# A change to a kernel

A Trainium2 kernel in raw Bass. Each change is traced through the code before it is run; then its result is given, and at the end why.

## The inputs

From the reference program:

~~~python
kernel_name = 'mk_xattn_ffn_d1_seqx_r8_6cfca1'
~~~

The reference program's inputs, by name, type and shape:

~~~text
x: float32 [16, 128, 256]
ctx_2048: float32 [16, 128, 256]
L0_xattn_gamma: float32 []
L0_ffn_Wg: float32 [2, 256]
L0_ffn_W0a: float32 [512, 256]
L0_ffn_b0a: float32 [512]
L0_ffn_W0b: float32 [256, 512]
L0_ffn_b0b: float32 [256]
L0_ffn_W1a: float32 [512, 256]
L0_ffn_b1a: float32 [512]
L0_ffn_W1b: float32 [256, 512]
L0_ffn_b1b: float32 [256]
~~~

## The kernel

This version passes the check below.

~~~python
from contextlib import ExitStack
import concourse.bass as bass
from concourse import mybir
F32 = mybir.dt.float32
F32R = mybir.dt.float32r
BF16 = mybir.dt.bfloat16
ACT = mybir.ActivationFunctionType
ALU = mybir.AluOpType
AX = mybir.AxisListType
B, C, L = 16, 128, 256
HEADS = 8
DH = C // HEADS
LC = L // 128
EXPERTS = 2
HID = 2 * L
HM = HID // 128
UNITS = EXPERTS * HM
EPS = 1e-5
SCALE = float(DH) ** -0.5
PAIRS = HEADS // 2
SLOTS = B * PAIRS
Q_PART = (1, 1, 0)
K_PART = (2, 3, 2)
STEP = 4
ROWS = DH * STEP
HIGH_ROW, LOW_ROW = ROWS - 1, ROWS - 1 - STEP
STACK = HIGH_ROW
LAST = B // 2 - 1
LEAD = 7
AHEAD = 4
EARLY = {3: -4}
READY = 3
WIDE = range(0, 4)
SPIN_FIRST = 28
SPIN = {-7: 3, -6: 3, -5: 3, -4: 4, -3: 3, -2: 3, -1: 3, 0: 3, 1: 3, 2: 3, 3: 3, 4: 3, 6: 3, 7: 3, 9: 3, 10: 3, 11: 3}
QK = 3
XV = 4
X1 = 6
def build(nc, qkin, xvin, w1, w2, b1, b2, wg, gamma, out):
    with ExitStack() as stack:
        def sb(name, shape, dt=F32):
            return stack.enter_context(nc.sbuf_tensor(name, shape, dt))
        def pb(name, shape, dt=F32):
            return stack.enter_context(nc.psum_tensor(name, shape, dt))
        def sem(name):
            return stack.enter_context(nc.semaphore(name))
        qk = sb("qk", [128, QK, 2, L])
        parts = sb("parts", [128, 2, 4, L], F32R)
        qkst = sb("qkst", [128, 4, PAIRS, 2, L], F32R)
        zeros = sb("zeros", [HEADS, L])
        xv = sb("xv", [128, XV, 2, L])
        vt = sb("vt", [128, 2, LC * HEADS, 32])
        w1t = sb("w1t", [128, LC, EXPERTS, HID])
        w1h = sb("w1h", [128, LC, EXPERTS, HID], F32R)
        w1l = sb("w1l", [128, LC, EXPERTS, HID], F32R)
        w2t = sb("w2t", [128, UNITS, L])
        w2h = sb("w2h", [128, UNITS, L], F32R)
        w2l = sb("w2l", [128, UNITS, L], F32R)
        b1t = sb("b1t", [128, UNITS])
        wgb = sb("wgb", [128, EXPERTS, L])
        wgd = sb("wgd", [128, L])
        gam = sb("gam", [128, 1])
        identf = sb("identf", [128, 128])
        onesb = sb("onesb", [128, 128], BF16)
        power = sb("power", [128, 2])
        bias = sb("bias", [128, EXPERTS, L])
        chosen = sb("chosen", [128, EXPERTS, L])
        mv1 = sb("mv1", [128, 2, 16])
        mv2 = sb("mv2", [128, 2, 16])
        nmax = sb("nmax", [128, 2, LC, 2, PAIRS])
        mhigh = sb("mhigh", [HEADS, 2, L], F32R)
        mlow = sb("mlow", [HEADS, 2, L], F32R)
        P = sb("P", [128, 2, PAIRS, 2, LC, L])
        ods = sb("ods", [128, 2, L])
        rden = sb("rden", [128, LC * HEADS])
        attT = sb("attT", [128, LC, C])
        x1 = sb("x1", [128, X1, L])
        xn = sb("xn", [128, 2, L])
        gate_prod = sb("gate_prod", [128, L])
        lead = sb("lead", [128, X1])
        mask = sb("mask", [128, X1, EXPERTS])
        xnTh = sb("xnTh", [128, 2, LC, 2 * C], F32R)
        xnTl = sb("xnTl", [128, 2, LC, 2 * C], F32R)
        hid = sb("hid", [128, UNITS, 2 * C])
        hidH = sb("hidH", [128, UNITS, 2 * C], F32R)
        hidL = sb("hidL", [128, UNITS, 2 * C], F32R)
        yt = sb("yt", [128, 2, L])
        y = sb("y", [128, 2, L])
        smax = pb("smax", [128, 2, LC, L])
        st = pb("st", [128, 2, LC, L])
        od = pb("od", [128, 2 * L])
        ff = pb("ff", [128, 2, 2, 2 * C])
        tr = pb("tr", [128, 2, LC, 128])
        s_qk = [sem(f"s_qk{n}") for n in range(QK)]
        s_xv = [sem(f"s_xv{n}") for n in range(XV)]
        s_w1, s_w2, s_small = sem("s_w1"), sem("s_w2"), sem("s_small")
        s_stk = [sem(f"s_stk{n}") for n in range(4)]
        s_mst = [sem(f"s_mst{n}") for n in range(4)]
        s_st = [sem(f"s_st{n}") for n in range(2)]
        s_const, s_ones, s_zeros, s_bias, s_wgd, s_vones = map(
            sem, ("s_const", "s_ones", "s_zeros", "s_bias", "s_wgd", "s_vones"))
        s_fill = [sem(f"s_fill{n}") for n in range(4)]
        s_stat1, s_aggr1, s_var1, s_rstd1, s_qn = map(sem, ("s_stat1", "s_aggr1", "s_var1", "s_rstd1", "s_qn"))
        s_hi, s_lo, s_q0, s_k0hi, s_k0lo = map(sem, ("s_hi", "s_lo", "s_q0", "s_k0hi", "s_k0lo"))
        s_smax, s_max, s_mT, s_mhi, s_mrow = map(sem, ("s_smax", "s_max", "s_mT", "s_mhi", "s_mrow"))
        s_sc, s_exp, s_vt, s_pv = map(sem, ("s_sc", "s_exp", "s_vt", "s_pv"))
        s_ods, s_odT, s_rden, s_attT, s_aT, s_x1 = map(
            sem, ("s_ods", "s_odT", "s_rden", "s_attT", "s_aT", "s_x1"))
        s_stat2, s_aggr2, s_var2, s_rstd2, s_xn = map(sem, ("s_stat2", "s_aggr2", "s_var2", "s_rstd2", "s_xn"))
        s_lead, s_mask, s_chosen, s_xb = map(sem, ("s_lead", "s_mask", "s_chosen", "s_xb"))
        s_xT, s_xTh, s_xTl, s_w1h, s_w1l = map(sem, ("s_xT", "s_xTh", "s_xTl", "s_w1h", "s_w1l"))
        s_g1, s_hid, s_g2 = sem("s_g1"), sem("s_hid"), sem("s_g2")
        s_hidHg, s_hidHr, s_hidL, s_w2h, s_w2l = map(sem, ("s_hidHg", "s_hidHr", "s_hidL", "s_w2h", "s_w2l"))
        s_lowr, s_lastH, s_lastL, s_lastg = map(sem, ("s_lowr", "s_lastH", "s_lastL", "s_lastg"))
        s_y0, s_y = sem("s_y0"), sem("s_y")
        block = stack.enter_context(nc.Block())
        def prepared(n):
            return [c for c in range(READY, B) if EARLY.get(c, PAIRS * (c - AHEAD) + 1) == n]
        def place(c, places):
            return c % places
        def turn(c, places):
            return c // places + 1
        def second(b, e):
            return od[:, 0:L] if (b, e) == (B - 1, EXPERTS - 1) else ff[:, b % 2, e, :]
        def stack_copy(eng, c, r):
            qp, kp, s = Q_PART[r], K_PART[r], place(c, 4)
            eng.dma_start(qkst[r:128:STEP, s, :, :, :].bitcast(F32),
                          parts[:, c % 2, qp:kp + 1:kp - qp, :].bitcast(F32)).then_inc(s_stk[s], 16)
        def row_copy(eng, c, n):
            row, s = (HIGH_ROW, LOW_ROW)[n], place(c, 4)
            eng.dma_start(qkst[row:row + 65:64, s, :, 0, :].bitcast(F32),
                          (mhigh, mlow)[n][:, c % 2, :].bitcast(F32)).then_inc(s_mst[s], 16)
        def stacked(c):
            return 16 * (len(Q_PART) * turn(c, 4) + turn(c, 4) - 1)
        def fill(eng, s):
            for side in range(2):
                eng.memset(qkst[:, s, :, side, :].bitcast(F32), float(side)).then_inc(s_fill[s], 1)
        @block.sync
        def _(sp):
            def load_qk(c):
                if c >= QK:
                    sp.wait_ge(s_lo, c - QK + 1)
                s = place(c, QK)
                sp.dma_start(qk[:, s, :, :].rearrange("p n l -> p (n l)"), qkin[c]).then_inc(s_qk[s], 16)
            def load_xv(c):
                if c >= XV:
                    sp.wait_ge(s_x1, c - XV + 1)
                sp.dma_start(xv[:, c % XV, :, :].rearrange("p n l -> p (n l)"), xvin[c]).then_inc(s_xv[c % XV], 16)
            def stacks(c):
                s = place(c, 4)
                if c < 4:
                    sp.wait_ge(s_fill[s], 2)
                else:
                    sp.wait_ge(s_zeros, 1)
                    sp.wait_ge(s_sc, PAIRS * (c - 3))
                    sp.dma_start(qkst[LOW_ROW:LOW_ROW + 65:64, s, :, 0, :].bitcast(F32),
                                 zeros[:, :]).then_inc(s_stk[s], 16)
                for r in range(3):
                    sp.wait_ge((s_hi, s_lo, s_lo)[r], c + 1)
                    stack_copy(sp, c, r)
            def max_row(c, n):
                sp.wait_ge((s_mhi, s_mrow)[n], c + 1)
                row_copy(sp, c, n)
            def load_weights(step):
                if step == 0:
                    sp.dma_start(gam[:, :], gamma.partition_broadcast(128)).then_inc(s_small, 16)
                    sp.dma_start(wgb[:, :, :].rearrange("p a c -> p (a c)"), wg.partition_broadcast(128)).then_inc(s_small, 16)
                    sp.dma_start(w1t[:, :, :, :].rearrange("p a e f -> p (a e f)"), w1).then_inc(s_w1, 16)
                if step == 1:
                    sp.dma_start(w2t[:, :, :].rearrange("p u l -> p (u l)"), w2).then_inc(s_w2, 16)
                    sp.dma_start(bias[:, :, :].rearrange("p e l -> p (e l)"), b2.partition_broadcast(128)).then_inc(s_bias, 16)
                    sp.dma_start(b1t[:, :], b1).then_inc(s_bias, 16)
            def store(b):
                sp.wait_ge(s_y, b + 1)
                sp.dma_start(out[b], y[:, b % 2, :]).then_inc(s_st[b % 2], 16)
            sp.dma_start(qk[:, 0, 0, :], qkin[0][:, 0:L]).then_inc(s_q0, 16)
            load_qk(1)
            load_qk(2)
            sp.wait_ge(s_fill[0], 2)
            sp.wait_ge(s_k0hi, 1)
            sp.wait_ge(s_hi, 1)
            stack_copy(sp, 0, 0)
            sp.wait_ge(s_lo, 1)
            stack_copy(sp, 0, 2)
            load_qk(3)
            stacks(1)
            stacks(2)
            load_xv(0)
            load_qk(4)
            max_row(0, 1)
            load_xv(1)
            for b in range(B):
                if b + 5 < B:
                    load_qk(b + 5)
                if b + 3 < B:
                    stacks(b + 3)
                if b + 1 < B:
                    for n in range(2):
                        max_row(b + 1, n)
                if b < 2:
                    load_weights(b)
                if b + 2 < B:
                    load_xv(b + 2)
                if b >= 5:
                    store(b - 5)
            for b in range(B - 5, B):
                store(b)
            for n in range(2):
                sp.wait_ge(s_st[n], 16 * (B // 2))
        @block.gpsimd
        def _(pool):
            def rstd(b, mv, count, s_var, s_rstd):
                pool.wait_ge(s_var, count)
                pool.tensor_tensor(mv[:, b % 2, 11:12], mv[:, b % 2, 10:11], power[:, 0:1], ALU.pow).then_inc(s_rstd, 1)
            def low(c):
                pool.wait_ge(s_hi, c + 1)
                pool.tensor_tensor(parts[:, c % 2, 0:4:3, :], qk[:, place(c, QK), :, :], parts[:, c % 2, 1:3, :],
                                   ALU.subtract).then_inc(s_lo, 1)
            def pad_values(b):
                pool.wait_ge(s_xv[b % XV], 16 * (b // XV + 1))
                if b >= 2:
                    pool.wait_ge(s_pv, b - 1)
                pool.tensor_copy(vt[:, b % 2, :, 0:DH], xv[:, b % XV, 1, :].rearrange("p (h d) -> p h d", d=DH)).then_inc(s_vt, 1)
            def low_hidden(i, e):
                pool.wait_ge((s_hidHg, s_hidHr)[e], i + 1)
                units = slice(e * HM, (e + 1) * HM)
                pool.tensor_tensor(hidL[:, units, :], hid[:, units, :], hidH[:, units, :], ALU.subtract).then_inc(s_hidL, 1)
            def masks(b):
                pool.wait_ge(s_lead, b + 1)
                for e, op in enumerate((ALU.is_ge, ALU.is_lt)):
                    pool.tensor_scalar(mask[:, b % X1, e:e + 1], lead[:, b % X1:b % X1 + 1], 0.0, None,
                                       op).then_inc(s_mask, 1)
            def add_bias(b):
                pool.wait_ge(s_mask, 2 * (b + 1))
                if b == 0:
                    pool.wait_ge(s_bias, 32)
                else:
                    pool.wait_ge(s_xb, EXPERTS * b)
                pool.tensor_tensor(chosen[:, :, :], bias[:, :, :],
                                   mask[:, b % X1, :].unsqueeze(2).to_broadcast([128, EXPERTS, L]), ALU.mult).then_inc(s_chosen, 1)
                pool.wait_ge(s_chosen, b + 1)
                for e in range(EXPERTS):
                    if e:
                        pool.wait_ge(s_xb, EXPERTS * b + e)
                    pool.tensor_tensor(x1[:, b % X1, :], x1[:, b % X1, :], chosen[:, e, :], ALU.add).then_inc(s_xb, 1)
            pool.memset(power[:, :], -0.5).then_inc(s_const, 1)
            fill(pool, 0)
            pool.memset(zeros[:, :], 0.0).then_inc(s_zeros, 1)
            pool.wait_ge(s_const, 1)
            rstd(0, mv1, 1, s_var1, s_rstd1)
            rstd(1, mv1, 2, s_var1, s_rstd1)
            pool.wait_ge(s_k0hi, 1)
            pool.tensor_tensor(parts[:, 0, 3, :], qk[:, 0, 1, :], parts[:, 0, 2, :], ALU.subtract).then_inc(s_k0lo, 1)
            pool.wait_ge(s_hi, 1)
            pool.tensor_tensor(parts[:, 0, 0, :], qk[:, 0, 0, :], parts[:, 0, 1, :], ALU.subtract).then_inc(s_lo, 1)
            low(1)
            rstd(2, mv1, 3, s_var1, s_rstd1)
            pool.memset(identf[:, :], 0.0).then_inc(s_const, 1)
            pool.wait_ge(s_const, 2)
            pool.affine_select(out=identf[:, :], in_=identf[:, :], compare_op=ALU.not_equal, fill=1.0,
                               base=0, pattern=[[-1, 128]], channel_multiplier=1).then_inc(s_const, 1)
            pool.memset(vt[:, :, :, DH:].rearrange("p s h d -> p (s h) d"), 0.0).then_inc(s_vones, 1)
            pool.wait_ge(s_vones, 1)
            pool.memset(vt[:, :, :, DH:DH + 1].rearrange("p s h d -> p (s h) d"), 1.0).then_inc(s_vones, 1)
            pool.wait_ge(s_vones, 2)
            low(2)
            fill(pool, 3)
            for n in range(-LEAD, SLOTS):
                b, j = divmod(n, PAIRS)
                odd = b % 2 == 1
                if j == 0 and b >= 4 and not odd:
                    low_hidden((b - 4) // 2, 1)
                if j == 1 and b >= 3 and odd:
                    low_hidden((b - 3) // 2, 0)
                for c in prepared(n):
                    rstd(c, mv1, c + 1, s_var1, s_rstd1)
                if j == 0 and b >= 2 and not odd:
                    rstd(b - 2, mv2, b - 2 + 1, s_var2, s_rstd2)
                if j == 3 and b >= 2 and not odd:
                    rstd(b - 1, mv2, b - 1 + 1, s_var2, s_rstd2)
                for c in prepared(n - 2 if n > 0 else n) if n else ():
                    low(c)
                if n == -1:
                    pad_values(0)
                if b < 0:
                    continue
                if j == 2 and b + 1 < B:
                    pad_values(b + 1)
                if b >= 3 and j == (2 if odd else 1):
                    masks(b - 3)
                    add_bias(b - 3)
                if 8 <= n < 12:
                    e, half = divmod(n - 8, LC)
                    pool.wait_ge(s_w1h, half + 1)
                    pool.tensor_tensor(w1l[:, half, e, :], w1t[:, half, e, :], w1h[:, half, e, :], ALU.subtract).then_inc(s_w1l, 1)
                if 12 <= n < 16:
                    units = slice(2 * (n - 12), 2 * (n - 11))
                    pool.wait_ge(s_w2h, (n - 12) // 2 + 1)
                    pool.tensor_tensor(w2l[:, units, :], w2t[:, units, :], w2h[:, units, :], ALU.subtract).then_inc(s_w2l, 1)
            rstd(B - 2, mv2, B - 2 + 1, s_var2, s_rstd2)
            masks(B - 3)
            add_bias(B - 3)
            rstd(B - 1, mv2, B - 1 + 1, s_var2, s_rstd2)
            for b in (B - 2, B - 1):
                masks(b)
                add_bias(b)
        @block.vector
        def _(dve):
            def moments(b, src, mv, count, s_stat, s_aggr, s_var):
                m = mv[:, b % 2, :]
                dve.bn_stats(m[:, 0:6], src).then_inc(s_stat, 1)
                dve.wait_ge(s_stat, count)
                dve.bn_aggr(m[:, 8:10], m[:, 0:6]).then_inc(s_aggr, 1)
                dve.wait_ge(s_aggr, count)
                dve.tensor_scalar_add(m[:, 10:11], m[:, 9:10], EPS).then_inc(s_var, 1)
            def moments1(c):
                if c == 0:
                    dve.wait_ge(s_q0, 16)
                else:
                    dve.wait_ge(s_qk[place(c, QK)], 16 * turn(c, QK))
                moments(c, qk[:, place(c, QK), 0, :], mv1, c + 1, s_stat1, s_aggr1, s_var1)
            def q_norm(c):
                m, q = mv1[:, c % 2, :], qk[:, place(c, QK), 0, :]
                dve.wait_ge(s_rstd1, c + 1)
                dve.tensor_scalar(q, q, m[:, 8:9], m[:, 11:12], ALU.subtract, ALU.mult).then_inc(s_qn, 1)
            def take_max(c, j):
                dve.wait_ge(s_smax, PAIRS * c + j + 1)
                if j == 0 and c >= 2:
                    dve.wait_ge(s_mT, c - 1)
                dve.tensor_reduce(nmax[:, c % 2, :, :, j].rearrange("p a e -> p e a"),
                                  (ff if c in WIDE and j % 2 else smax)[:, :, :, :], AX.X, ALU.max,
                                  negate=True).then_inc(s_max, 1)
            def max_parts(c):
                dve.wait_ge(s_mhi, c + 1)
                if c >= 2:
                    dve.wait_ge(s_mst[place(c - 2, 4)], 32 * turn(c - 2, 4))
                dve.tensor_tensor(mlow[:, c % 2, :], tr[0:HEADS, 1, :, :].rearrange("p a t -> p (a t)"),
                                  mhigh[:, c % 2, :], ALU.subtract).then_inc(s_mrow, 1)
            def normalise(b):
                dve.wait_ge(s_odT, b + 1)
                by_head = od[:, :].rearrange("p (n d) -> p n d", d=32)
                dve.reciprocal(rden[:, :], by_head[:, :, DH]).then_inc(s_rden, 1)
                dve.wait_ge(s_rden, b + 1)
                dve.tensor_tensor(attT[:, :, :].rearrange("p a (h d) -> p (a h) d", d=DH), by_head[:, :, 0:DH],
                                  rden[:, :].unsqueeze(2).to_broadcast([128, LC * HEADS, DH]),
                                  ALU.mult).then_inc(s_attT, 1)
            def residual(b):
                dve.wait_ge(s_aT, b + 1)
                if b == 0:
                    dve.wait_ge(s_small, 32)
                dve.wait_ge(s_xv[b % XV], 16 * (b // XV + 1))
                if b >= X1:
                    dve.wait_ge(s_y, b - X1 + 1)
                dve.scalar_tensor_tensor(out=x1[:, b % X1, :], in0=od[:, 0:L], scalar=gam[:, 0:1], in1=xv[:, b % XV, 0, :],
                                         op0=ALU.mult, op1=ALU.add).then_inc(s_x1, 1)
            def moments2(b):
                dve.wait_ge(s_x1, b + 1)
                moments(b, x1[:, b % X1, :], mv2, b + 1, s_stat2, s_aggr2, s_var2)
            def x_norm(b):
                m = mv2[:, b % 2, :]
                dve.wait_ge(s_rstd2, b + 1)
                if b >= 2:
                    dve.wait_ge(s_xT, b - 1)
                dve.tensor_scalar(xn[:, b % 2, :], x1[:, b % X1, :], m[:, 8:9], m[:, 11:12],
                                  ALU.subtract, ALU.mult).then_inc(s_xn, 1)
            def gate(b):
                if b == 0:
                    dve.tensor_tensor(wgd[:, :], wgb[:, 0, :], wgb[:, 1, :], ALU.subtract).then_inc(s_wgd, 1)
                    dve.wait_ge(s_wgd, 1)
                dve.wait_ge(s_xn, b + 1)
                dve.tensor_tensor_reduce(out=gate_prod[:, :], in0=xn[:, b % 2, :], in1=wgd[:, :], scale=1.0,
                                         scalar=0.0, op0=ALU.mult, op1=ALU.add,
                                         accum_out=lead[:, b % X1:b % X1 + 1]).then_inc(s_lead, 1)
            def low_xT(b):
                here = (slice(None), b // 2 % 2, slice(None), slice(b % 2 * C, (b % 2 + 1) * C))
                dve.wait_ge(s_xTh, b + 1)
                dve.tensor_tensor(xnTl[here], tr[:, 0, :, :], xnTh[here], ALU.subtract).then_inc(s_xTl, 1)
            def high_gelu(i):
                dve.wait_ge(s_hid, UNITS * i + HM)
                if i:
                    dve.wait_ge(s_g2, 2 * i)
                dve.tensor_copy(hidH[:, 0:HM, :], hid[:, 0:HM, :]).then_inc(s_hidHg, 1)
            def low_relu(i):
                dve.wait_ge(s_hidHr, i + 1)
                dve.tensor_tensor(hidL[:, HM:UNITS, :], hid[:, HM:UNITS, :], hidH[:, HM:UNITS, :],
                                  ALU.subtract).then_inc(s_lowr, 1)
            def split_last(m):
                units = slice(2 * m, 2 * m + 2)
                dve.wait_ge(s_hid, UNITS * LAST + 2 * m + 2)
                dve.wait_ge(s_g2, 2 * LAST)
                dve.tensor_copy(hidH[:, units, :], hid[:, units, :]).then_inc(s_lastH, 1)
                dve.wait_ge(s_lastH, m + 1)
                dve.tensor_tensor(hidL[:, units, :], hid[:, units, :], hidH[:, units, :], ALU.subtract).then_inc(s_lastL, 1)
            def first_sum(b):
                t = b % 2
                dve.wait_ge(s_xb, 2 * (b + 1))
                dve.scalar_tensor_tensor(out=yt[:, t, :], in0=ff[:, t, 0, :], scalar=mask[:, b % X1, 0:1],
                                         in1=x1[:, b % X1, :], op0=ALU.mult, op1=ALU.add).then_inc(s_y0, 1)
            def second_sum(b, count):
                t = b % 2
                dve.wait_ge(s_y0, count)
                dve.wait_ge(s_st[t], 16 * (b // 2))
                dve.scalar_tensor_tensor(out=y[:, t, :], in0=second(b, 1), scalar=mask[:, b % X1, 1:2],
                                         in1=yt[:, t, :], op0=ALU.mult, op1=ALU.add).then_inc(s_y, 1)
            def final(b):
                t = b % 2
                dve.wait_ge(s_g2, b + 1)
                dve.wait_ge(s_xb, 2 * (b + 1))
                dve.scalar_tensor_tensor(out=yt[:, t, :], in0=ff[:, t, 0, :], scalar=mask[:, b % X1, 0:1],
                                         in1=x1[:, b % X1, :], op0=ALU.mult, op1=ALU.add).then_inc(s_y0, 1)
                dve.wait_ge(s_y0, b + 1)
                if b >= 2:
                    dve.wait_ge(s_st[t], 16 * (b // 2))
                dve.scalar_tensor_tensor(out=y[:, t, :], in0=ff[:, t, 1, :], scalar=mask[:, b % X1, 1:2],
                                         in1=yt[:, t, :], op0=ALU.mult, op1=ALU.add).then_inc(s_y, 1)
            dve.memset(onesb[:, :], 1.0).then_inc(s_ones, 1)
            dve.memset(hid[:, 0, :], 0.0).then_inc(s_ones, 1)
            fill(dve, 2)
            moments1(0)
            moments1(1)
            q_norm(0)
            q_norm(1)
            moments1(2)
            q_norm(2)
            for n in range(-LEAD, SLOTS):
                b, j = divmod(n, PAIRS)
                c, k = divmod(n + LEAD, PAIRS)
                odd = b % 2 == 1
                if j == 0 and b >= 3 and odd:
                    x_norm(b - 2)
                    if b >= 5:
                        final(b - 5)
                    low_xT(b - 2)
                    if b >= 5:
                        final(b - 4)
                if c < B:
                    take_max(c, k)
                if j == 1 and b >= 3 and odd:
                    high_gelu((b - 3) // 2)
                if j == 1 and b >= 2 and not odd:
                    normalise(b - 1)
                    x_norm(b - 2)
                if k == 0 and 2 <= c <= B:
                    max_parts(c - 1)
                for p in prepared(n):
                    moments1(p)
                if n == PAIRS - 1 - LEAD:
                    max_parts(0)
                if j == 1 and b >= 3 and odd:
                    gate(b - 2)
                if j == 2 and odd and b >= 1:
                    normalise(b - 1)
                if j == 2 and b >= 2 and not odd:
                    residual(b - 1)
                    moments2(b - 1)
                for p in prepared(n - 1):
                    q_norm(p)
                if j == 3 and odd and b >= 1:
                    residual(b - 1)
                if j == 3 and b >= 2 and not odd:
                    low_xT(b - 2)
                    gate(b - 2)
                if j == 0 and b >= 2 and not odd:
                    moments2(b - 2)
            moments2(B - 2)
            low_relu(LAST - 1)
            x_norm(B - 2)
            gate(B - 2)
            normalise(B - 1)
            low_xT(B - 2)
            residual(B - 1)
            moments2(B - 1)
            final(B - 4)
            x_norm(B - 1)
            final(B - 3)
            low_xT(B - 1)
            gate(B - 1)
            for m in range(UNITS // 2):
                split_last(m)
            dve.wait_ge(s_lastg, 1)
            first_sum(B - 1)
            dve.wait_ge(s_g2, B - 1)
            first_sum(B - 2)
            second_sum(B - 2, B)
            dve.wait_ge(s_g2, B)
            second_sum(B - 1, B - 1)
        @block.scalar
        def _(act):
            def high(c):
                act.wait_ge(s_qn, c + 1)
                if c >= 2:
                    act.wait_ge(s_stk[place(c - 2, 4)], stacked(c - 2))
                act.activation(parts[:, c % 2, 1:3, :], qk[:, place(c, QK), :, :], ACT.Copy).then_inc(s_hi, 1)
            def exp(b, j):
                if j == 0 and b >= 2:
                    act.wait_ge(s_pv, b - 1)
                act.wait_ge(s_sc, PAIRS * b + j + 1)
                act.activation(P[:, b % 2, j, :, :, :].rearrange("p e a l -> p (e a l)"),
                               st[:, :, :, :].rearrange("p e a l -> p (e a l)"), ACT.Exp,
                               scale=SCALE).then_inc(s_exp, 1)
            def copy_max(c):
                if c >= 2:
                    act.wait_ge(s_mst[place(c - 2, 4)], 32 * turn(c - 2, 4))
                act.wait_ge(s_mT, c + 1)
                act.activation(mhigh[:, c % 2, :], tr[0:HEADS, 1, :, :].rearrange("p a t -> p (a t)"),
                               ACT.Copy).then_inc(s_mhi, 1)
            def copy_od(b):
                act.wait_ge(s_pv, b + 1)
                act.activation(ods[:, :, :].rearrange("p g l -> p (g l)"), od[:, :], ACT.Copy).then_inc(s_ods, 1)
            def high_xT(b):
                act.wait_ge(s_xT, b + 1)
                act.activation(xnTh[:, b // 2 % 2, :, b % 2 * C:(b % 2 + 1) * C], tr[:, 0, :, :],
                               ACT.Copy).then_inc(s_xTh, 1)
            def high_relu(i):
                act.wait_ge(s_hid, UNITS * (i + 1))
                if i:
                    act.wait_ge(s_g2, 2 * i)
                act.activation(hidH[:, HM:UNITS, :], hid[:, HM:UNITS, :], ACT.Copy).then_inc(s_hidHr, 1)
            def hidden(i, u):
                if u % 2 == 0:
                    act.wait_ge(s_g1, UNITS // 2 * i + u // 2 + 1)
                if u == 0 and i or u == HM and 0 < i < LAST:
                    act.wait_ge(s_hidL, EXPERTS * (i - 1) + u // HM + 1)
                if u == HM and i == LAST:
                    act.wait_ge(s_lowr, 1)
                act.activation(hid[:, u, :], ff[:, u // 2 % 2, u % 2, :],
                               ACT.Gelu if u < HM else ACT.Relu, bias=b1t[:, u:u + 1]).then_inc(s_hid, 1)
            act.dma_start(qk[:, 0, 1, :], qkin[0][:, L:2 * L]).then_inc(s_qk[0], 16)
            act.wait_ge(s_const, 1)
            for side in range(2):
                act.activation(qkst[:, 1, :, side, :], power[:, 0:1].unsqueeze(2).to_broadcast([128, PAIRS, L]), ACT.Copy,
                               scale=-2.0 * side).then_inc(s_fill[1], 1)
            act.wait_ge(s_qk[0], 16)
            act.activation(parts[:, 0, 2, :], qk[:, 0, 1, :], ACT.Copy).then_inc(s_k0hi, 1)
            act.wait_ge(s_qn, 1)
            act.activation(parts[:, 0, 1, :], qk[:, 0, 0, :], ACT.Copy).then_inc(s_hi, 1)
            act.wait_ge(s_fill[0], 2)
            act.wait_ge(s_k0lo, 1)
            act.wait_ge(s_hi, 1)
            stack_copy(act, 0, 1)
            high(1)
            high(2)
            for n in range(-LEAD, SLOTS):
                b, j = divmod(n, PAIRS)
                c, k = divmod(n + LEAD, PAIRS)
                odd = b % 2 == 1
                first = b >= 3 and odd
                if j == 0 and first:
                    high_xT(b - 2)
                if j == 1 and first:
                    if b == 3:
                        act.wait_ge(s_bias, 32)
                    for u in range(4):
                        if u == 2 and c <= B:
                            copy_max(c - 1)
                        hidden((b - 3) // 2, u)
                if j == 2 and first:
                    for u in range(4, 6):
                        hidden((b - 3) // 2, u)
                if b >= 0:
                    exp(b, j)
                if n == PAIRS - 1 - LEAD:
                    copy_max(0)
                    act.wait_ge(s_mhi, 1)
                    row_copy(act, 0, 0)
                if n in (6, 7):
                    act.wait_ge(s_w1, 16)
                    act.activation(w1h[:, n - 6, :, :], w1t[:, n - 6, :, :], ACT.Copy).then_inc(s_w1h, 1)
                if n in (10, 11):
                    act.wait_ge(s_w2, 16)
                    half = slice((n - 10) * HM, (n - 9) * HM)
                    act.activation(w2h[:, half, :], w2t[:, half, :], ACT.Copy).then_inc(s_w2h, 1)
                for p in prepared(n - 2 if n > 0 else n - 1) if n else ():
                    high(p)
                if k == 0 and 2 <= c <= B and not first:
                    copy_max(c - 1)
                if b >= 1 and j == (1 if odd else 0):
                    copy_od(b - 1)
                if j == 2 and b >= 2 and not odd:
                    high_xT(b - 2)
                if j == 2 and first:
                    for u in range(6, 8):
                        hidden((b - 3) // 2, u)
                if j == 3 and first:
                    high_relu((b - 3) // 2)
            copy_od(B - 1)
            high_xT(B - 2)
            high_xT(B - 1)
            for u in range(UNITS):
                hidden(LAST, u)
        @block.tensor
        def _(pe):
            def spin(bank, count):
                for _ in range(count):
                    pe.matmul(bank, onesb[:, :], hid[:, 0, :].bitcast(BF16), start=True, stop=True)
            def maxima(c, j):
                s, wide = place(c, 4), c in WIDE
                if j == 0:
                    pe.wait_ge(s_stk[s], stacked(c))
                if PAIRS * c + j > wide:
                    pe.wait_ge(s_max, PAIRS * c + j - wide)
                for a in range(LC):
                    for e in range(2):
                        rows = slice(64 * e, 64 * e + STACK)
                        mm = pe.matmul((ff if wide and j % 2 else smax)[:, e, a, :], qkst[rows, s, j, 0, a * 128:(a + 1) * 128],
                                       qkst[rows, s, j, 1, :], start=True, stop=True)
                mm.then_inc(s_smax, 1)
            def scores(b, j):
                s = place(b, 4)
                if j == 0:
                    pe.wait_ge(s_mst[s], 32 * turn(b, 4))
                if b or j:
                    pe.wait_ge(s_exp, PAIRS * b + j)
                for a in range(LC):
                    for e in range(2):
                        rows = slice(64 * e, 64 * e + ROWS)
                        mm = pe.matmul(st[:, e, a, :], qkst[rows, s, j, 1, a * 128:(a + 1) * 128],
                                       qkst[rows, s, j, 0, :], start=True, stop=True)
                mm.then_inc(s_sc, 1)
            def values(b):
                pe.wait_ge(s_exp, PAIRS * (b + 1))
                pe.wait_ge(s_vt, b + 1)
                if b:
                    pe.wait_ge(s_x1, b)
                for e in range(2):
                    for a in range(LC):
                        for j in range(PAIRS):
                            mm = pe.matmul(od[32 * j:32 * j + 32, e * L:(e + 1) * L], vt[:, b % 2, HEADS * a + PAIRS * e + j, :],
                                           P[:, b % 2, j, e, a, :], start=a == 0, stop=a == LC - 1)
                mm.then_inc(s_pv, 1)
            def transpose_od(b):
                pe.wait_ge(s_ods, b + 1)
                for a in range(LC):
                    for e in range(2):
                        mm = pe.transpose(od[:, (2 * a + e) * 128:(2 * a + e + 1) * 128],
                                          ods[:, e, a * 128:(a + 1) * 128], identf[:, :])
                mm.then_inc(s_odT, 1)
            def transpose_att(b):
                pe.wait_ge(s_attT, b + 1)
                for a in range(LC):
                    mm = pe.transpose(od[:, a * 128:(a + 1) * 128], attT[:, a, :], identf[:, :])
                mm.then_inc(s_aT, 1)
            def transpose_max(c, after):
                pe.wait_ge(s_max, PAIRS * (c + 1))
                if after:
                    pe.wait_ge(s_xTl, after)
                if c:
                    pe.wait_ge(s_mrow, c)
                for a in range(LC):
                    mm = pe.transpose(tr[0:HEADS, 1, a, :], nmax[:, c % 2, a, :, :].rearrange("p e j -> p (e j)"), identf[:, :])
                mm.then_inc(s_mT, 1)
            def transpose_x(b, after):
                pe.wait_ge(s_xn, b + 1)
                if b:
                    pe.wait_ge(s_xTl, b)
                pe.wait_ge(s_mrow, after)
                for a in range(LC):
                    mm = pe.transpose(tr[:, 0, a, :], xn[:, b % 2, a * 128:(a + 1) * 128], identf[:, :])
                mm.then_inc(s_xT, 1)
            def gemm1(i, u):
                e, m = divmod(u, HM)
                if u == 0:
                    pe.wait_ge(s_xTl, 2 * i + 2)
                    if i == 0:
                        pe.wait_ge(s_max, PAIRS * WIDE.stop)
                if i == 0 and m == 0:
                    pe.wait_ge(s_w1l, LC * (e + 1))
                if u in (0, 2) and i:
                    pe.wait_ge(s_y, 2 * i - 1 + u // 2)
                if u >= 4 and u % 2 == 0:
                    pe.wait_ge(s_hid, UNITS * i + u - 2)
                for a in range(LC):
                    for n, (w, xs) in enumerate(((w1h, xnTh), (w1h, xnTl), (w1l, xnTh))):
                        mm = pe.matmul(ff[:, u // 2 % 2, u % 2, :], w[:, a, e, m * 128:(m + 1) * 128],
                                       xs[:, i % 2, a, :], start=a == 0 and n == 0, stop=a == LC - 1 and n == 2)
                if u % 2:
                    mm.then_inc(s_g1, 1)
            def high_pass(b, e):
                t = b % 2
                if e == 0:
                    pe.wait_ge(s_hid, UNITS * (b // 2) + (UNITS if t else UNITS - 2))
                elif b == B - 1:
                    pe.wait_ge(s_x1, B)
                if b // 2 < LAST:
                    pe.wait_ge((s_hidHg, s_hidHr)[e], b // 2 + 1)
                if b == 0:
                    pe.wait_ge(s_w2l, UNITS // 4 * (e + 1))
                for u in range(e * HM, (e + 1) * HM):
                    if b // 2 == LAST and u % 2 == 0:
                        pe.wait_ge(s_lastH, u // 2 + 1)
                    for n, w in enumerate((w2h, w2l)):
                        pe.matmul(second(b, e), hidH[:, u, t * C:(t + 1) * C], w[:, u, :],
                                  start=u == e * HM and n == 0, stop=False)
            def low_pass(b, e):
                t = b % 2
                if b // 2 == LAST - 1 and e:
                    pe.wait_ge(s_lowr, 1)
                elif b // 2 < LAST:
                    pe.wait_ge(s_hidL, EXPERTS * (b // 2) + e + 1)
                for u in range(e * HM, (e + 1) * HM):
                    if b // 2 == LAST and u % 2 == 0:
                        pe.wait_ge(s_lastL, u // 2 + 1)
                    mm = pe.matmul(second(b, e), hidL[:, u, t * C:(t + 1) * C], w2h[:, u, :],
                                   start=False, stop=u % HM == HM - 1)
                if e == EXPERTS - 1:
                    mm.then_inc(s_g2, 1)
                if e == 0 and b == B - 1:
                    mm.then_inc(s_lastg, 1)
            pe.wait_ge(s_ones, 2)
            spin(od[:, :], SPIN_FIRST)
            for n in range(-LEAD, SLOTS):
                b, j = divmod(n, PAIRS)
                c, k = divmod(n + LEAD, PAIRS)
                if b >= 0:
                    scores(b, j)
                if c < B:
                    maxima(c, k)
                if n <= PAIRS:
                    spin(od[:, :], SPIN.get(n, 0))
                if n == PAIRS - 1 - LEAD:
                    pe.wait_ge(s_const, 3)
                    transpose_max(0, 0)
                odd = b % 2 == 1
                if k == 0 and 2 <= c <= B:
                    transpose_max(c - 1, max(0, b - 1 if odd else b - 2))
                if odd and b >= 1:
                    i = (b - 3) // 2
                    if j == 0 and b >= 3:
                        transpose_x(b - 2, b + 1)
                        if b >= 5:
                            high_pass(b - 4, 1)
                            low_pass(b - 4, 1)
                        for u in range(0, 4):
                            gemm1(i, u)
                    if j == 1:
                        if b == 1:
                            pe.wait_ge(s_vones, 2)
                        values(b - 1)
                        if b >= 3:
                            for u in range(4, 6):
                                gemm1(i, u)
                    if j == 2:
                        pe.wait_ge(s_ods, b)
                        spin(od[:, :], SPIN.get(n, 0))
                        transpose_od(b - 1)
                        if b >= 3:
                            for u in range(6, 8):
                                gemm1(i, u)
                    if j == 3:
                        if b < 3:
                            pe.wait_ge(s_mrow, b + 2)
                            spin(tr[:, :, :, :], SPIN.get(n, 0))
                        transpose_att(b - 1)
                        if b >= 3:
                            high_pass(b - 3, 0)
                            low_pass(b - 3, 0)
                elif b >= 2:
                    if j == 0:
                        values(b - 1)
                    if j == 1:
                        pe.wait_ge(s_ods, b)
                        spin(od[:, :], SPIN.get(n, 0))
                        transpose_od(b - 1)
                        if b >= 4:
                            high_pass(b - 4, 1)
                    if j == 2:
                        if b < 3:
                            pe.wait_ge(s_mrow, b + 2)
                            spin(tr[:, :, :, :], SPIN.get(n, 0))
                        transpose_att(b - 1)
                        if b >= 4:
                            high_pass(b - 3, 0)
                            low_pass(b - 4, 1)
                        transpose_x(b - 2, min(b + 2, B))
                    if j == 3:
                        if b < 3:
                            pe.wait_ge(s_xTl, b - 1)
                            spin(tr[:, :, :, :], SPIN.get(n, 0))
                        if b >= 4:
                            low_pass(b - 3, 0)
            high_pass(B - 3, 0)
            values(B - 1)
            low_pass(B - 3, 0)
            high_pass(B - 4, 1)
            transpose_x(B - 2, B)
            transpose_od(B - 1)
            low_pass(B - 4, 1)
            transpose_att(B - 1)
            high_pass(B - 3, 1)
            low_pass(B - 3, 1)
            transpose_x(B - 1, B)
            for u in range(UNITS):
                gemm1(LAST, u)
            for b in (B - 2, B - 1):
                high_pass(b, 0)
                low_pass(b, 0)
            for b in (B - 2, B - 1):
                high_pass(b, 1)
                low_pass(b, 1)
def kernel(x, ctx_2048, L0_xattn_gamma, L0_ffn_Wg, L0_ffn_W0a, L0_ffn_b0a, L0_ffn_W0b, L0_ffn_b0b,
           L0_ffn_W1a, L0_ffn_b1a, L0_ffn_W1b, L0_ffn_b1b):
    import concourse.bacc as bacc
    import numpy as np
    from concourse.bass_utils import run_bass_kernel_spmd
    f = np.ascontiguousarray
    ctx = np.asarray(ctx_2048)
    x = np.asarray(x)
    qk = np.stack([x, ctx], axis=2).reshape(B, 2, PAIRS, DH, 2, L).transpose(0, 1, 3, 2, 4, 5)
    v = ctx.reshape(B, HEADS, DH, LC, 128).transpose(0, 4, 3, 1, 2).reshape(B, 128, L)
    xv = np.stack([x, v], axis=2)
    w1 = np.stack([np.asarray(L0_ffn_W0a), np.asarray(L0_ffn_W1a)])
    w1 = w1.reshape(EXPERTS, HID, LC, 128).transpose(3, 2, 0, 1)
    w2 = np.stack([np.asarray(L0_ffn_W0b), np.asarray(L0_ffn_W1b)])
    w2 = w2.reshape(EXPERTS, L, HM, 128).transpose(3, 0, 2, 1)
    b1 = np.stack([np.asarray(L0_ffn_b0a), np.asarray(L0_ffn_b1a)]).reshape(UNITS, 128).T
    b2 = np.stack([np.asarray(L0_ffn_b0b), np.asarray(L0_ffn_b1b)])
    arrays = {
        "qk": f(qk.reshape(B, 128, -1)), "xv": f(xv.reshape(B, 128, -1)),
        "w1": f(w1.reshape(128, -1)), "w2": f(w2.reshape(128, -1)), "b1": f(b1),
        "b2": f(b2.reshape(-1)), "wg": f(np.asarray(L0_ffn_Wg).reshape(-1)),
        "gamma": f(np.asarray(L0_xattn_gamma).reshape(1)),
    }
    nc = bacc.Bacc("TRN2", target_bir_lowering=False, num_devices=1)
    args = [nc.dram_tensor(f"in_{n}", a.shape, F32, kind="ExternalInput").ap() for n, a in arrays.items()]
    out = nc.dram_tensor("out", (B, C, L), F32, kind="ExternalOutput").ap()
    build(nc, *args, out)
    r = run_bass_kernel_spmd(nc, [{f"in_{n}": a for n, a in arrays.items()}], core_ids=[0])
    return r.results[0]["out"]
~~~

## The check

Each version is built for the chip and then run in the instruction-level simulator with its race detector on. The run must end, and the outputs must be finite and agree with the reference within bounds. A version can fail by a data race, a semaphore race, a deadlock, NaN or inf, wrong values, a read of memory that it has not written, or a refusal by the build. The simulator fills memory that was never written with NaN and refuses most reads of bytes that still belong to an earlier tile.

## Change 1, to the kernel above

~~~diff
--- before.py
+++ after.py
@@ -274,9 +274,9 @@
                     low_hidden((b - 3) // 2, 0)
                 for c in prepared(n):
                     rstd(c, mv1, c + 1, s_var1, s_rstd1)
-                if j == 0 and b >= 2 and not odd:
-                    rstd(b - 2, mv2, b - 2 + 1, s_var2, s_rstd2)
-                if j == 3 and b >= 2 and not odd:
+                if j == 3 and b >= 1 and odd:
+                    rstd(b - 1, mv2, b - 1 + 1, s_var2, s_rstd2)
+                if j == 2 and b >= 2 and not odd:
                     rstd(b - 1, mv2, b - 1 + 1, s_var2, s_rstd2)
                 for c in prepared(n - 2 if n > 0 else n) if n else ():
                     low(c)
@@ -286,7 +286,7 @@
                     continue
                 if j == 2 and b + 1 < B:
                     pad_values(b + 1)
-                if b >= 3 and j == (2 if odd else 1):
+                if b >= 3 and j == 2:
                     masks(b - 3)
                     add_bias(b - 3)
                 if 8 <= n < 12:
@@ -297,7 +297,6 @@
                     units = slice(2 * (n - 12), 2 * (n - 11))
                     pool.wait_ge(s_w2h, (n - 12) // 2 + 1)
                     pool.tensor_tensor(w2l[:, units, :], w2t[:, units, :], w2h[:, units, :], ALU.subtract).then_inc(s_w2l, 1)
-            rstd(B - 2, mv2, B - 2 + 1, s_var2, s_rstd2)
             masks(B - 3)
             add_bias(B - 3)
             rstd(B - 1, mv2, B - 1 + 1, s_var2, s_rstd2)
@@ -368,6 +367,8 @@
                     dve.tensor_tensor(wgd[:, :], wgb[:, 0, :], wgb[:, 1, :], ALU.subtract).then_inc(s_wgd, 1)
                     dve.wait_ge(s_wgd, 1)
                 dve.wait_ge(s_xn, b + 1)
+                if b:
+                    dve.wait_ge(s_lead, b)
                 dve.tensor_tensor_reduce(out=gate_prod[:, :], in0=xn[:, b % 2, :], in1=wgd[:, :], scale=1.0,
                                          scalar=0.0, op0=ALU.mult, op1=ALU.add,
                                          accum_out=lead[:, b % X1:b % X1 + 1]).then_inc(s_lead, 1)
@@ -427,7 +428,6 @@
                 c, k = divmod(n + LEAD, PAIRS)
                 odd = b % 2 == 1
                 if j == 0 and b >= 3 and odd:
-                    x_norm(b - 2)
                     if b >= 5:
                         final(b - 5)
                     low_xT(b - 2)
@@ -436,10 +436,10 @@
                 if c < B:
                     take_max(c, k)
                 if j == 1 and b >= 3 and odd:
+                    gate(b - 3)
                     high_gelu((b - 3) // 2)
                 if j == 1 and b >= 2 and not odd:
                     normalise(b - 1)
-                    x_norm(b - 2)
                 if k == 0 and 2 <= c <= B:
                     max_parts(c - 1)
                 for p in prepared(n):
@@ -457,12 +457,12 @@
                     q_norm(p)
                 if j == 3 and odd and b >= 1:
                     residual(b - 1)
+                    moments2(b - 1)
                 if j == 3 and b >= 2 and not odd:
+                    x_norm(b - 1)
                     low_xT(b - 2)
-                    gate(b - 2)
                 if j == 0 and b >= 2 and not odd:
-                    moments2(b - 2)
-            moments2(B - 2)
+                    x_norm(b - 2)
             low_relu(LAST - 1)
             x_norm(B - 2)
             gate(B - 2)
~~~

### Trace

1. The diff, in order.
   - Pool: `rstd` on mv2 moves. Even indices now run at odd b, j 3 (`rstd(b - 1, ...)`, b >= 1); odd indices run at even b, j 2. Touches mv2 col 11, s_var2, s_rstd2.
   - Pool: `masks(b - 3)`/`add_bias(b - 3)` move to j 2 for even b too. Touches lead, mask, chosen, x1, s_lead, s_xb.
   - Pool tail: `rstd(B - 2, ...)` is dropped.
   - DVE `gate`: adds `dve.wait_ge(s_lead, b)` for b > 0.
   - DVE: `x_norm(b - 2)` leaves odd j 0 and even j 1. `gate(b - 3)` is added at odd j 1, and the `gate(b - 2)` at even j 3 goes.
   - DVE: `moments2(b - 1)` is added at odd j 3, `x_norm(b - 1)` at even j 3, and `x_norm(b - 2)` replaces `moments2(b - 2)` at even j 0. The tail `moments2(B - 2)` is dropped.

2. Does every index still run once, in ascending order? This matters because waits such as `s_rstd2, b + 1` use counts.
   - moments2: 0 at b=1 j3, 1 at b=2 j2, 2 at b=3 j3, ..., 13 at b=14 j2, 14 at b=15 j3, 15 in the tail.
   - rstd on mv2: 0 at b=1 j3, 1 at b=2 j2, ..., 14 at b=15 j3, 15 in the tail.
   - x_norm: 0 and 1 at b=2 (j0, j3), ..., 12 and 13 at b=14, 14 and 15 in the tail.
   - gate: 0 and 1 at b=3 j1, ..., 12 and 13 at b=15 j1, 14 and 15 in the tail.
   - masks: 0 at b=3, ..., 12 at b=15, 13 to 15 in the tail.

   Sixteen of each, so the counts keep their meaning.

3. Can `rstd` read a variance of the wrong image? mv2 has two slots. `moments2(2)` at b=3 j3 rewrites slot 0. `x_norm(0)`, its last DVE reader, was issued at b=2 j0, and `gate(0)` at b=3 j1 waits for its completion through s_xn. `x_norm(0)` had waited for `s_rstd2 >= 1`, so Pool's read and write of slot 0 were finished too. Slot 1: `moments2(1)` at b=2 j2, `x_norm(1)` at b=2 j3, `moments2(3)` at b=4 j2. `rstd(2)` waits for s_var2 = 3, raised only after the new column 10 is written. The internal s_stat2 and s_aggr2 waits, counts b+1, still stand inside `moments`.

4. Same-engine reads after writes on VectorE need a wait or an explicit drain between them, since the Trainium skill (VectorE) warns that the per-op DRAIN alone does not make them safe. The new `moments2(b - 1)` follows `residual(b - 1)` directly; its first line is `dve.wait_ge(s_x1, b + 1)`, which for image 0 asks 1. `x_norm` reads x1 after that same wait, mean columns after the s_aggr2 wait, and column 11 after s_rstd2. The gate reads xn after `dve.wait_ge(s_xn, b + 1)`. Each is closed by a printed wait.

5. Can xn be overwritten while still wanted? Slot is b % 2. `x_norm(2)` at b=4 j0 writes slot 0 and waits `s_xT >= 1`, covering `transpose_x(0)`. The delayed reader `gate(0)` runs at b=3 j1, earlier in DVE order. `x_norm(3)` at b=4 j3 waits `s_xT >= 2`, and `gate(1)` also ran at b=3 j1. Last trips: gate 12 and 13 at b=15 j1 precede x_norm 14 and 15. The later gate still precedes every overwrite.

6. Two gates are now adjacent, and both write gate_prod. `gate(1)` waits s_lead >= 1, raised by `gate(0)`; `gate(14)` waits 14. Only DVE raises s_lead and the waits ascend, so no other increment can satisfy one. gate(0) first builds wgd from wgb, whose load was waited for by `residual(0)` (`s_small, 32`) at b=1 j3.

7. Does `add_bias` overwrite x1 before `x_norm` reads it? `masks(b)` waits `s_lead >= b+1`, which comes from `gate(b)`, which waited for `x_norm(b)` through s_xn. Lead slots repeat after six: `gate(6)` at b=9 follows `residual(6)`, which waits s_y >= 1. `final(0)` had waited `s_xb >= 2`, after `masks(0)`. Both hold.

8. Does the earlier Pool `rstd` close a cycle? First trip, n=7: Pool waits for `moments2(0)`, with `low(5)` queued behind it. DVE at n=7 needs `take_max(3,2)` and s_aT >= 1. PE's `transpose_att(0)` needs s_mrow >= 3, raised by `max_parts(2)` at n=5. Nothing there needs image 5; its maxima begin at n=13. In general `low(b+4)` sits behind this wait at n=4b+3 and is needed by maxima at n=4b+9.

9. Middle trip, b=4. DVE j0 `x_norm(2)` needs rstd(2), Pool b=3 j3, which needs moments2(2), DVE b=3 j3. PE j2 `transpose_x(2)` then has s_xn = 3 and s_xTl = 2 (`low_xT(1)`, b=3 j0). Pool j2 `rstd(3)` needs `moments2(3)`, DVE j2, which needs `transpose_att(3)`, issued before `transpose_x(2)`. DVE j3 `x_norm(3)` now stands before `low_xT(2)`; its waits are s_rstd2 >= 4 and s_xT >= 2, neither depending on `low_xT(2)`. PE b=5 j0 `transpose_x(3)` gets s_xn = 4 and s_xTl = 3. The warm-up spin at n=11 waits s_xTl >= 1, behind `x_norm(1)`, which needs only `rstd(1)` of Pool n=10.

10. Do delayed masks block the finals? `final(0)` and `final(1)` at DVE b=5 j0 want s_xb 2 and 4. Add_bias 0 and 1 are at Pool b=3 j2 and b=4 j2, with leads from b=3 j1. Ahead of the second on Pool are `rstd(3)`, satisfied by DVE b=4 j2, and `pad_values(5)`, needing s_pv >= 4 from `values(3)` at PE b=4 j0. `low_hidden(0,1)` at b=4 j0 needs only `high_relu(0)`, ACT b=3 j3. `gemm1(1,0)` asks s_y >= 1, raised by `final(0)`. No cycle.

11. Tail. Pool ends the loop with `rstd(14)`, fed by `moments2(14)` at DVE b=15 j3, then adds image 13 and waits s_var2 = 16. DVE's `x_norm(14)` waits s_rstd2 >= 15 and s_xT >= 13, from `transpose_x(12)` at PE b=14 j2. `moments2(15)` in the tail follows `residual(15)`. `low_relu(LAST - 1)` now comes straight after the loop and waits s_hidHr, raised by ACT at b=15 j3. The removed calls have their replacements inside the loop.

12. No new operand type, buffer or bank appears; the moved instructions keep their shapes. The riskiest new access is the late `gate(b - 3)` read of xn against `x_norm` of the same slot, closed by the s_lead wait of `gate(b - 2)`, which stands between `gate(b - 3)` at odd j 1 and `x_norm(b - 2)` at the next even j 0. The adjacent gate_prod writes are closed by the added s_lead wait. The forecast is a pass.

Verdict before the run: it passes the check (chance of passing: 92 in 100).

### Result

The version passed the check. It also gave the right result on a Trainium2 chip.

## Why change 1 passed

A near version failed with a data race:

~~~text
RaceCondition: Single-core race (core 0)
WRITE(gate_prod) without proper synchronization with prior op WRITE(gate_prod) which is DVE instruction #243, but this WRITE is only synchronized with DVE instructions through #241.
Prior Instruction I-1388 : DVE TENSOR_TENSOR_REDUCE wait:S[s_xn]>=11 out=[dt.float32@gate_prod_set:[[256, 128], [1, 256]], dt.float32@lead_set+4:[[6, 128], [1, 1]]] in=[dt.float32@xn_set:[[512, 128], [1, 256]], dt.float32@wgd_set:[[256, 128], [1, 256]], 0, 1] isa_opcode=174 verify=True op_name=TENSOR_TENSOR_REDUCE rd1_en=True subdim=0 shape=CustomDveShape.TTSS imm2=0.0 row=1 perf_max=0 stateful=False 
[cut]
~~~

From that version to this one (the hunks that bear on the fault; 15 others are left out):

~~~diff
--- before.py
+++ after.py
@@ -393,4 +368,6 @@
                     dve.wait_ge(s_wgd, 1)
                 dve.wait_ge(s_xn, b + 1)
+                if b:
+                    dve.wait_ge(s_lead, b)
                 dve.tensor_tensor_reduce(out=gate_prod[:, :], in0=xn[:, b % 2, :], in1=wgd[:, :], scale=1.0,
                                          scalar=0.0, op0=ALU.mult, op1=ALU.add,
~~~

The place most exposed is `gate_prod`. After the change, one odd trip issues `gate(b - 3)` and later `gate(b - 2)`, and both write that one buffer. The added `dve.wait_ge(s_lead, b)` makes the second wait for the first's completion increment.

The near version lacks that line. Its message names two `WRITE(gate_prod)`; the prior one waits `s_xn>=11`, so it is `gate(10)`, at b = 13, j = 1. The later writer is cut and is likely `gate(11)`. Its own wait, `s_xn` at 12, concerns `x_norm(11)`, issued before `gate(10)`, so it orders nothing.

The pairs at b = 3 to 11 have `moments1(7)` to `moments1(15)` between the gates, whose `s_stat` wait follows the first gate. At b = 13 `prepared(53)` is empty. Only `high_gelu` and `max_parts` remain, and neither waits on a later DVE increment. This explains why image 10 is named.

Before the change the gates stood in different trips; between `gate(10)` and `gate(11)`, `final(8)` waited on `s_y0`. The rule, from the message, is that DVE queue order alone does not order two writes. The ordering of the moved rstd, x_norm and mask calls is kept by their count waits.

The trace in hindsight. Step 6 decided it: the `s_lead` wait closes the double write.

Step 6 is false in "Two gates are now adjacent", repeated in step 12 as "The adjacent gate_prod writes". `high_gelu` stands between them in the loop, `max_parts` too for b = 3 to 13, and `moments1` too for b = 3 to 11. The bare pairs are at b = 13 (images 10, 11) and b = 15 (images 12, 13); the trace did not separate these.

The other counts recount correctly, among them `s_mrow` 3 for `transpose_att(0)` and `s_xT` 13 for `x_norm(14)`. The pass settles the deadlock doubts of steps 8 to 11 in the simulator, and the chip run gave the right result. No step rests on left-out lines.

To carry over. When calls that write one scratch buffer on VectorE are moved into the same loop trip, look for a wait on the first write's completion between them, and test the late trips where intervening helper calls drop out.
